# A change to a kernel

A Trainium2 kernel in raw Bass. Each change is traced through the code before it is run; then its result is given, and at the end why.

## The inputs

From the reference program:

~~~python
kernel_name = 'mk_metaformer_d2_conv_nhwc256_r4_c0e1d2'
~~~

The reference program's inputs, by name, type and shape:

~~~text
x: float32 [32, 16, 16, 64]
L0_conv_w1: float32 [3, 3, 64, 64]
L0_conv_b1: float32 [64]
L0_conv_w2: float32 [3, 3, 64, 64]
L0_conv_b2: float32 [64]
L0_ffn_router_w: float32 [8, 64]
L0_ffn_w1: float32 [8, 64, 64]
L0_ffn_b1: float32 [8, 64]
L0_ffn_w2: float32 [8, 64, 64]
L0_ffn_b2: float32 [8, 64]
L1_conv_Wd: float32 [8, 64, 64]
L1_conv_Wc: float32 [64, 512]
L1_conv_bc: float32 [64]
L1_ffn_Wr: float32 [64, 8]
L1_ffn_br: float32 [8]
L1_ffn_W1: float32 [8, 64, 64]
L1_ffn_b1: float32 [8, 64]
L1_ffn_g1: float32 [8, 64]
L1_ffn_be1: float32 [8, 64]
L1_ffn_m1: float32 [8, 64]
L1_ffn_v1: float32 [8, 64]
L1_ffn_W2: float32 [8, 64, 64]
L1_ffn_b2: float32 [8, 64]
L1_ffn_g2: float32 [8, 64]
L1_ffn_be2: float32 [8, 64]
L1_ffn_m2: float32 [8, 64]
L1_ffn_v2: float32 [8, 64]
L1_ffn_Wo: float32 [8, 64, 64]
L1_ffn_bo: float32 [8, 64]
~~~

## The kernel

This version passes the check below. Parts that the changes do not touch are left out, as marked.

~~~python
from contextlib import ExitStack
import concourse.bass as bass
from concourse import mybir
ALU = mybir.AluOpType
ACT = mybir.ActivationFunctionType
AX = mybir.AxisListType
F32 = mybir.dt.float32
F32R = mybir.dt.float32r
P = 128
B, H, W, C = 32, 16, 16, 64
E = 8
T = 4
NP = B // 2
KP = E // 2
CH = P * T
NB = NP // 2
T2 = 2 * T
NG = 4
GP = NP // NG
M = H * W
# ... lines 21 to 26 stand in the diff
ROW = {name: KP * n for n, name in enumerate(VECS)}
ROW_GB1 = KP * len(VECS)
ROW_GB2 = ROW_GB1 + 1
ROW_BC = ROW_GB1 + 2
# ... lines 31 to 33 left out
def wait(eng, sem, value):
    if isinstance(value, int) and value <= 0:
        return
    eng.wait_ge(sem, value)
# ... lines 38 to 41 left out
def metaformer_kernel(nc, a, out):
    ctx = ExitStack()
    with ctx:
        def sb(name, shape, dt=F32):
            return ctx.enter_context(nc.sbuf_tensor(name, shape, dt))
# ... lines 47 to 50 left out
        pair = [ctx.enter_context(nc.psum_tensor(f"pair{i}", [P, 2, 512], F32)) for i in range(4)]
        bank = [pair[i // 2][:, i % 2, :] for i in range(8)]
        x = sb("x", [P, NP, T * C])
        xn = sb("xn", [P, NP, T * C])
# ... lines 55 to 61 stand in the diff
        same_img = sb("same_img", [P, P])
        half_ident = sb("half_ident", [P, C])
        half_mean = sb("half_mean", [P, P])
        sel_f = sb("sel_f", [P, KP, P])
        sel = sb("sel", [P, KP, P], F32R)
        rank = sb("rank", [P, T2 * E])
        neg_half = sb("neg_half", [P, 16])
# ... lines 69 to 76 left out
        b2m = sb("b2m", [T2 * E, T2, C])
# ... lines 78 to 83 left out
        f1f = sb("f1f", [P, E * C])
        f2 = sb("f2", [P, KP, C])
        fo = sb("fo", [P, KP, C])
        fo2 = sb("fo2", [P, E, C])
        bo = sb("bo", [2 * E, C])
        wr = sb("wr", [C, E])
        br = sb("br", [P, E])
        bn1 = sb("bn1", [P, 2, KP])
# ... lines 92 to 108 left out
        Pm = sb("Pm", [P, NP, C + 1])
        Qm = sb("Qm", [P, NP, C + 1])
# ... lines 111 to 115 left out
        gspread = sb("gspread", [P, NP, C])
        xc = sb("xc", [P, T2, C])
        xnb = sb("xnb", [P, 2, T2, C])
        xs = sb("xs", [P, 3, CH])
        scaled = sb("scaled", [P, 2, 2, 2, 2 * P])
        yTs = sb("yTs", [P, CH])
        yTf = sb("yTf", [P, 2, 2 * P])
        one1 = sb("one1", [P, T2 * E])
        m12 = sb("m12", [P, 6, T2])
        tmp, raw1, one2, diff = (bank[7][:, T2 * E * n:T2 * E * (n + 1)] for n in range(4, 8))
        both = sb("both", [P, T2 * E])
        cw = sb("cw", [P, T2 * E])
        cT = sb("cT", [T2 * E, 2, P])
        c_dram = nc.dram_tensor("c_dram", [NB, 2, E, CH], F32)
        xp = sb("xp", [P, 2, PADH, 2, PADW])
        cvs = sb("cvs", [P, 2, 2, 2, P])
        ln_sum = sb("ln_sum", [P, 2, 2, T2])
        ln_var = sb("ln_var", [P, 2, 2, T2])
# ... lines 134 to 139 stand in the diff
        feat = xT_flat[:, 10 * P:12 * P].rearrange("p (j n) -> p j n", n=C)
        featT = xT_flat[0:C, 12 * P:16 * P]
        fl = sb("fl", [P, 4, T, E])
        fm = sb("fm", [P, 4, T])
        whl = sb("whl", [P, T, 2, E], F32R)
        wT = sb("wT", [2 * E, T * P], F32R)
        wspread = ln_x[:, :, :, :, :].rearrange("p s v t c -> p (s v) (t c)").rearrange("p k (u t n) -> p k u t n", u=2, t=T)
        b2sel = sb("b2sel", [P, KP, 2, E])
        u16 = sb("u16", [2 * E, C])
        ctab = sb("ctab", [P, T * C])
        S = sem
# ... lines 151 to 156 left out
        w_hi, router_ready, f2_scaled, b2_sel = (S(n) for n in ("w_hi", "router_ready", "f2_scaled", "b2_sel"))
# ... lines 158 to 232 left out
        ln_normed = [S(f"ln_normed{st}") for st in range(2)]
        ln_last_normed, ln_eps = S("ln_last_normed"), S("ln_eps")
        mix_T = S("mix_T")
        mix_padded = S("mix_padded")
        conv_done = S("conv_done")
        conv_copied = S("conv_copied")
        mix_back_done = S("mix_back_done")
        mix_added = S("mix_added")
        ffn_T = S("ffn_T")
        ffn_T_copied = S("ffn_T_copied")
        batch_sum = S("batch_sum")
        rt_tensor = S("rt_tensor")
        rt_logits = S("rt_logits")
        rt_vector = S("rt_vector")
        rt_scalar = S("rt_scalar")
        rt_exp_table = S("rt_exp_table")
        rt_spread = S("rt_spread")
        rt_copied_vector = S("rt_copied_vector")
        rt_copied_scalar = S("rt_copied_scalar")
        const_added = S("const_added")
        layer1_done = S("layer1_done")
        layer1_relu = S("layer1_relu")
        layer2_done = S("layer2_done")
        layer2_scaled = S("layer2_scaled")
        layer3_done = S("layer3_done")
        ffn_y_copied = S("ffn_y_copied")
        ffn_y_back = S("ffn_y_back")
        ffn_added = S("ffn_added")
# ... lines 261 to 268 left out
        def halves(j):
            return slice(C * j, C * (j + 1))
# ... lines 271 to 276 left out
        def _(sp):
# ... lines 278 to 309 left out
            for half in range(2):
                s = slice(C * half, C * (half + 1))
                sp.dma_start(f1f[s, :].rearrange("p (e h) -> p e h", e=E), a["L1_ffn_W1"].rearrange("e c h -> c e h")).then_inc(w_ffn, 16)
                sp.dma_start(f2[s, :, :], a["L1_ffn_W2"].rearrange("(k two) h o -> two h k o", two=2)[half]).then_inc(w_ffn, 16)
                sp.dma_start(fo[s, :, :], a["L1_ffn_Wo"].rearrange("(k two) h c -> two h k c", two=2)[half]).then_inc(w_ffn, 16)
                sp.dma_start(fo2[s, :, :], a["L1_ffn_Wo"].rearrange("e h c -> h e c")).then_inc(w_ffn, 16)
            for part in range(2):
                sp.dma_start(bo[E * part:E * (part + 1), :], a["L1_ffn_bo"]).then_inc(w_ffn, 16)
            sp.dma_start(wr[:, :], a["L1_ffn_Wr"]).then_inc(w_ffn, 16)
            sp.dma_start(br[:, :], rep(a["L1_ffn_br"].rearrange("(a e) -> a e", a=1), 0, P)).then_inc(w_ffn, 16)
            for b in range(NB):
# ... lines 321 to 323 left out
                for k in range(KP):
                    wait(sp, hidden_scaled, KP * (b - 2) + k + 1)
                    wait(sp, c_spread[k], 32 * b)
                    for th in range(2):
                        sp.dma_start(spread[b % 2][halves(th), 2 * k:2 * k + 2, :, :].rearrange("p e i n -> p (e i n)"),
                                     rep(c_dram.ap()[b, th, 2 * k:2 * k + 2].rearrange("(a e) n -> a (e n)", a=1), 0, C)).then_inc(c_spread[k], 16)
            for b in range(NB):
                sp.wait_ge(ffn_added, b + 1)
                sp.dma_start(o_dram[:, 2 * b:2 * b + 2, :], x[:, 2 * b:2 * b + 2, :]).then_inc(stored, 16)
# ... lines 333 to 346 stand in the diff
            g.memset(neg_half[:, :], -0.5).then_inc(consts, 1)
            g.memset(pos_half[:, :], 0.5).then_inc(consts, 1)
            g.memset(vec_rows[:, :], 0.0).then_inc(zeroed, 1)
            g.memset(b2m[:, :, :], 0.0).then_inc(zeroed, 1)
            g.memset(ident[:, :], 0.0).then_inc(consts, 1)
            g.memset(half_ident[:, :], 0.0).then_inc(consts, 1)
            g.memset(half_mean[:, :], 0.0).then_inc(consts, 1)
# ... lines 354 to 365 left out
            fill(ident[:, :], 1.0, 0, [[-1, P]]).then_inc(consts, 1)
# ... lines 367 to 398 left out
            g.memset(fsum[:, :, :], 0.0).then_inc(consts_v, 1)
# ... lines 400 to 404 left out
            for i, n in enumerate("12"):
                g.tensor_scalar(bn_t[:, 2 * i, :], col("L1_ffn_v" + n), EPS_BN, None, ALU.add).then_inc(bn_step, 1)
            for i in range(2):
                pool.wait_ge(bn_step, i + 1)
                g.tensor_tensor(bn_t[:, 2 * i + 1, :], bn_t[:, 2 * i, :], neg_half[:, 0:KP], ALU.pow).then_inc(bn_pow, 1)
            for i, (n, bn) in enumerate((("1", bn1), ("2", bn2))):
# ... lines 411 to 417 left out
                g.tensor_tensor(bn[:, 1, :], bn_t[:, 2 * i + 1, :], col("L1_ffn_be" + n), ALU.add).then_inc(bn_step, 1)
            pool.wait_ge(bn_step, 10)
            g.tensor_scalar(bn2[:, 2, :], bn2[:, 1, :], -1.0, None, ALU.mult).then_inc(bn_step, 1)
            def moe_x1(b):
# ... lines 422 to 428 left out
                g.tensor_tensor(blk(x, b), blk(x, b), blk(xn, b), ALU.add).then_inc(x1_ready, 1)
            def moe_rstd(b):
# ... lines 431 to 434 left out
                g.tensor_scalar(veps[:, 0:T2], mv[:, 0:T2, 1], EPS_T, None, ALU.add).then_inc(moe_var_eps, 1)
                pool.wait_ge(moe_var_eps, b + 1)
                wait(pool, moe_normed, b)
                g.tensor_tensor(rstd[:, 0:T2], veps[:, 0:T2], neg_half[:, 0:T2], ALU.pow).then_inc(moe_rstd_ready, 1)
# ... lines 439 to 444 left out
            def moe_mult(b):
# ... lines 446 to 451 left out
                g.tensor_tensor(xnb[:, b % 2].rearrange("p (t i) c -> p t i c", i=2), xc[:, :, :].rearrange("p (i t) c -> p t i c", i=2),
                                rep(rstd[:, 0:T2].rearrange("p (i t o) -> p t i o", i=2, o=1), 3, C), ALU.mult).then_inc(moe_normed, 1)
            def moe_resid(b):
# ... lines 455 to 458 left out
                g.tensor_tensor(xb, xb, xnb[:, b % 2].rearrange("p (t i) c -> p t i c", i=2), ALU.add).then_inc(moe_residual, 1)
# ... lines 460 to 480 left out
            def ln_scale(st, b):
                pool.wait_ge(ln_var_ready[st], b + 1)
                wait(pool, ln_normed[st], b - 1)
                g.tensor_tensor(ln_rstd[:, st, b % 2, :], ln_var[:, st, b % 2, :], neg_half[:, 0:T2], ALU.pow).then_inc(ln_rstd_ready[st], 1)
            def ffn_normed(b):
# ... lines 486 to 489 left out
                g.tensor_tensor(ln_x[:, 1, b % 2].rearrange("p (t i) c -> p t i c", i=2), xc_, rs_, ALU.mult).then_inc(ln_normed[1], 1)
                if b < NB - 2:
                    pool.wait_ge(ln_normed[1], b + 1)
                    g.tensor_tensor(fsum[:, :, :], fsum[:, :, :], ln_x[:, 1, b % 2], ALU.add).then_inc(batch_sum, 1)
            for st in range(2):
                g.memset(ln_sq[st][:, :, C:C + 1], EPS_T if st else EPS_C).then_inc(ln_eps, 1)
            ln_scale(0, 0)
            ln_scale(0, 1)
            ln_scale(0, 2)
            for b in range(NB + 1):
                if b + 3 < NB:
# ... lines 501 to 507 stand in the diff
            with g.Fori(0, NB) as b:
                g.tensor_tensor(x[:, bass.ds(2 * b, 2), :], x[:, bass.ds(2 * b, 2), :], ct, ALU.add).then_inc(const_added, 1)
        @block.vector
        def _(dve):
# ... lines 512 to 514 left out
            v.memset(Pm[:, :, C:C + 1], 1.0).then_inc(ones_set, 1)
            v.memset(b2sel[:, :, :, :], 0.0).then_inc(own_zero, 1)
# ... lines 517 to 527 left out
            def tok_aggr(gr):
# ... lines 529 to 535 left out
                v.tensor_scalar(quarter_var[:, gr % 2, :], mv2[:, gr % 2, :, 1], EPS_C, 0.25, ALU.add, ALU.mult).then_inc(tok_quarter_var, 1)
            def tok_chain(gr, first=0):
# ... lines 538 to 545 left out
                v.tensor_tensor(twice_std[:, u, :], var_over[:, u, :], half_std[:, u, :], ALU.add).then_inc(tok_twice_std, 1)
# ... lines 547 to 561 left out
            def traces(gr):
                gs = group(gr)
                dve.wait_ge(trace_done, gr + 1)
                v.tensor_reduce(trace[:, gs], bank[gr][:, COL_TRACE:COL_TRACE + 16].rearrange("p (i t) -> p i t", t=T), AX.X,
                                ALU.add).then_inc(trace_ready, 1)
# ... lines 567 to 569 left out
            def normal(gr):
                dve.wait_ge(rtrace_ready, gr + 1)
                dve.wait_ge(gram_done, gr + 1)
                v.tensor_tensor(Pm[:, group(gr), 0:C], state(gr, C), over(rtrace[:, group(gr)], GP), ALU.mult).then_inc(A_ready, 1)
            def take_q(gr, k):
                n = C + 1 if k % 2 else C
                dve.wait_ge(ns_square[gr], k + 1)
                v.scalar_tensor_tensor(out=Qm[:, group(gr), 0:n], in0=state(gr, n), scalar=-THIRD[k], in1=Pm[:, group(gr), 0:n],
                                       op0=ALU.mult, op1=ALU.add).then_inc(ns_q[gr], 1)
                if k == 0:
                    v.tensor_copy(Qm[:, group(gr), C:C + 1], state(gr, C + 1)[:, :, C:C + 1]).then_inc(ns_q[gr], 1)
            def take_p(gr, k):
                n = C if k % 2 else C + 1
                dve.wait_ge(ns_cube[gr], k + 1)
                v.scalar_tensor_tensor(out=Pm[:, group(gr), 0:n], in0=state(gr, n), scalar=-THIRD[k], in1=Qm[:, group(gr), 0:n],
                                       op0=ALU.mult, op1=ALU.add).then_inc(ns_p[gr], 1)
            def apply_third(gr):
                gs = group(gr)
                dve.wait_ge(third_vec, gr + 1)
                v.scalar_tensor_tensor(out=cvec[:, gs], in0=bank[gr][:, COL_THIRD:COL_THIRD + GP], scalar=-THIRD[ROUNDS], in1=Qm[:, gs, C],
                                       op0=ALU.mult, op1=ALU.add).then_inc(third_applied, 1)
# ... lines 591 to 635 left out
            def route(b, part, ahead=NB):
# ... lines 637 to 644 left out
                if part == 0:
# ... lines 646 to 661 left out
                    v.scalar_tensor_tensor(out=tmp, in0=one1[:, :], scalar=-3.0e38, in1=lg, op0=ALU.mult, op1=ALU.add).then_inc(route_step, 1)
# ... lines 663 to 669 left out
                if part == 1:
# ... lines 671 to 680 left out
                    TT(both[:, :], one1[:, :], one2, ALU.add).then_inc(route_step, 1)
                if part == 2:
# ... lines 683 to 687 left out
                    TT(cw[:, :], diff, both[:, :], ALU.add).then_inc(route_step, 1)
            def moe_add(b):
# ... lines 690 to 692 left out
                v.tensor_tensor(xb, xb, bank[7 if b == NB - 1 else 6], ALU.add).then_inc(moe_added, 1)
            def moe_scale(b, k):
# ... lines 695 to 698 left out
                v.tensor_tensor(scaled[:, N % 2].rearrange("p u i n -> p i u n"),
                                pair[N % 2][:, :, :].rearrange("p i (u n) -> p i u n", u=2),
                                spread[b % 2][:, 2 * k:2 * k + 2, :, :].rearrange("p u i n -> p i u n"), ALU.mult).then_inc(hidden_scaled, 1)
            def ln_start(st, b):
                if st:
                    dve.wait_ge(mix_added, b + 1)
                else:
                    dve.wait_ge(moe_added, b + 1)
                v.tensor_reduce(ln_sum[:, st, b % 2, :], blk(x, b), AX.X, ALU.add).then_inc(ln_summed[st], 1)
                dve.wait_ge(ln_summed[st], b + 1)
                wait(dve, ln_squared[st], b - 1)
                wait(dve, ln_normed[st], b - 1)
                v.scalar_tensor_tensor(out=ln_c[:, st, b % 2], in0=over(ln_sum[:, st, b % 2, :], T2), scalar=-1.0 / C, in1=blk(x, b),
                                       op0=ALU.mult, op1=ALU.add).then_inc(ln_centred[st], 1)
            def ln_vars(st, b):
                dve.wait_ge(ln_squared[st], b + 1)
                dve.wait_ge(ln_eps, st + 1)
                wait(dve, ln_rstd_ready[st], b - 1)
                v.tensor_reduce(ln_var[:, st, b % 2, :], ln_sq[st], AX.X, ALU.add).then_inc(ln_var_ready[st], 1)
# ... lines 718 to 723 stand in the diff
                                ALU.mult).then_inc(ln_last_normed if st else ln_normed[0], 1)
            def mix_add(b):
                dve.wait_ge(mix_back_done, b + 1)
                xb = x[:, 2 * b:2 * b + 2, :].rearrange("p i n -> p (i n)")
                v.tensor_tensor(xb, xb, bank[7], ALU.add).then_inc(mix_added, 1)
            def scale_f2():
                dve.wait_ge(s2_spread, 1)
                dve.wait_ge(w_ffn, W_FFN)
                for j in range(2):
                    s2 = bank[6][halves(j), :].rearrange("p (k n) -> p k n", n=P)[:, :, halves(j)]
                    v.tensor_tensor(f2[halves(j), :, :], f2[halves(j), :, :], s2, ALU.mult).then_inc(f2_scaled, 1)
            def x1_gated(b):
                dve.wait_ge(gate_ready, 1)
                gx = blk(xn, 0).rearrange("p (i t) c -> p i t c", t=T)
                gb = rep(gate[:, 0:2, :].rearrange("p i (o c) -> p i o c", o=1), 2, T)
                v.tensor_tensor(gx, gx, gb, ALU.mult).then_inc(first_x1, 1)
            def x1_added(b):
                dve.wait_ge(first_x1, 1)
                v.tensor_tensor(blk(x, 0), blk(x, 0), blk(xn, 0), ALU.add).then_inc(first_x1, 1)
# ... lines 743 to 818 left out
            for half in range(2):
                flat = b2sel[halves(half), :, :, :].rearrange("p k s e -> p (k s e)")
                step = 2 * E + 2
                for part in range(2):
                    first = E * part + half
                    v.tensor_copy(flat[:, first:first + (KP - 1) * step + 1:step], bn2[halves(half), 1, :]).then_inc(b2_sel, 1)
            for half in range(2):
                for two in range(2):
                    v.tensor_copy(neg_shift2[halves(half), :, two], bn2[halves(two), 2, :]).then_inc(neg_shift_dup, 1)
# ... lines 828 to 854 left out
            ln_vars(0, 0)
            moe_scale(b, 1)
            ln_start(0, 1)
            ln_mult(0, 0)
            moe_scale(b, 2)
            moe_add(b - 1)
            ln_vars(0, 1)
            moe_scale(b, 3)
            ln_start(0, 2)
# ... lines 864 to 869 stand in the diff
                if b + 2 < NB:
                    ln_mult(0, b + 2)
                if 1 <= b <= NB:
                    mix_add(b - 1)
# ... lines 874 to 893 stand in the diff
            rstep(R_SUB, v.tensor_tensor(fl[:, 1], fl[:, 0], over(fm[:, 0, :], T, E), ALU.subtract))
            dve.wait_ge(rt_scalar, 1)
            rstep(R_SUM, v.tensor_reduce(fm[:, 1, :], fl[:, 2], AX.X, ALU.add))
            dve.wait_ge(rt_vector, R_SUM)
            rstep(R_REC, v.reciprocal(fm[:, 2, :], fm[:, 1, :]))
            dve.wait_ge(rt_vector, R_REC)
            rstep(R_W, v.tensor_tensor(fl[:, 3], fl[:, 2], over(fm[:, 2, :], T, E), ALU.mult))
            dve.wait_ge(rt_vector, R_W)
            rstep(R_WH, v.tensor_copy(whl[:, :, 0, :], fl[:, 3]))
            dve.wait_ge(rt_vector, R_WH)
# ... lines 904 to 910 stand in the diff
                wait(dve, layer3_done, n - 1)
                if k % 2:
                    dve.wait_ge(rt_copied_scalar, k // 2 + 1)
                else:
                    dve.wait_ge(rt_copied_vector, k // 2 + 1)
                for u in range(2):
                    h = pair_of("layer2", n)[:, u, :].rearrange("p (j n) -> p j n", j=2)
                    w = rep(wspread[:, k, u].rearrange("p (o t) n -> p o (t n)", o=1), 1, 2)
                    v.scalar_tensor_tensor(out=hid2[:, n % 2, u, :].rearrange("p (j n) -> p j n", j=2), in0=h,
                                           scalar=neg_shift2[:, k, u:u + 1], in1=w, op0=ALU.max, op1=ALU.mult).then_inc(layer2_scaled, 1)
            def ffn_add(b):
# ... lines 922 to 924 left out
                v.tensor_tensor(xb, xb, pair_of("back", b)[:, 0, :], ALU.add).then_inc(ffn_added, 1)
            spread_in(0)
            dve.wait_ge(neg_shift_dup, 4)
# ... lines 928 to 934 stand in the diff
                    ffn_add(n // KP - 1)
            ffn_add(NB - 1)
        @block.scalar
        def _(act_e):
# ... lines 939 to 943 left out
            def tok_norm(gr):
                act_e.wait_ge(tok_bias_ready, gr + 1)
                xg = x[:, group(gr), :].rearrange("p i (t c) -> p (i t) c", c=C)
                ng = xn[:, group(gr), :].rearrange("p i (t c) -> p (i t) c", c=C)
                for t in range(SCALAR_SLOTS):
                    last = s.activation(ng[:, t, :], xg[:, t, :], ACT.Identity, scale=tok_rstd[:, gr % 2, t:t + 1],
                                        bias=tok_bias[:, gr % 2, t:t + 1])
                last.then_inc(tok_normed_scalar, 1)
            def rows_copy(gr):
                wait(act_e, gram_done, gr - 1)
                for c in range(2):
                    act_e.wait_ge(rows_T, 2 * gr + c + 1)
                    s.activation(xT[:, gr % 2, c, :], bank[4 + c][:, :], ACT.Copy).then_inc(rows_T_copied, 1)
            def gate_relu(gr):
                act_e.wait_ge(conv1_done, gr + 1)
                act_e.wait_ge(cols_ready, 1)
                s.activation(g1[:, group(gr)], bank[gr][:, COL_C1:COL_C1 + GP], ACT.Relu, bias=cols[:, ROW_GB1:ROW_GB1 + 1]).then_inc(conv1_relu, 1)
            def gate_tanh(gr):
                act_e.wait_ge(conv2_done, gr + 1)
                act_e.wait_ge(cols_ready, 2)
                s.activation(g2[:, group(gr)], bank[gr][:, COL_C2:COL_C2 + GP], ACT.Tanh, scale=0.5, bias=half_gb2[:, 0:1]).then_inc(conv2_tanh, 1)
            def gate_out(gr):
                act_e.wait_ge(gate_in_psum, gr + 1)
                s.activation(gate[:, group(gr), :].rearrange("p i c -> p (i c)"), bank[4 + gr % 2][:, 0:GP * C], ACT.Copy).then_inc(gate_ready, 1)
# ... lines 968 to 975 left out
            s.activation(cols[:, :], bank[7][:, 0:NROWS], ACT.Copy).then_inc(cols_ready, 1)
            act_e.wait_ge(cols_ready, 1)
            s.activation(half_gb2[:, :], cols[:, ROW_GB2:ROW_GB2 + 1], ACT.Copy, scale=0.5).then_inc(cols_ready, 1)
# ... lines 979 to 981 left out
            s.activation(wdT[:, :, 0, :], bank[6][0:C, :].rearrange("p (d c) -> p d c", d=8), ACT.Copy).then_inc(conv_wTs, 1)
            rows_copy(2)
            tok_norm(3)
            s.activation(wdT[:, :, 1, :], bank[6][0:C, :].rearrange("p (d c) -> p d c", d=8), ACT.Copy).then_inc(conv_wTs, 1)
            rows_copy(3)
            act_e.wait_ge(conv_wT, 2)
            s.activation(wcT[:, :, :].rearrange("p d c -> p (d c)"), bank[7][0:C, :], ACT.Copy).then_inc(conv_wTs, 1)
            act_e.wait_ge(consts_v, 2)
            for i in range(2):
                s.activation(router[halves(i), i, :], cols[halves(i), ROW_ROUTER:ROW_B1], ACT.Copy).then_inc(router_ready, 1)
            act_e.wait_ge(consts, 24)
            s.activation(sel[:, :, :], sel_f[:, :, :], ACT.Copy).then_inc(w_hi, 1)
# ... lines 994 to 1000 left out
            s.activation(vconv[:, :, :], bank[7][:, :].rearrange("p (d o) -> p d o", d=8), ACT.Copy).then_inc(conv_vs, 1)
            def evac_x(b):
                act_e.wait_ge(tok_T, b + 1)
                wait(act_e, hidden_done, KP * (b - 2))
                s.activation(xs[:, b % 3, :], bank[6], ACT.Copy).then_inc(tok_T_copied, 1)
            def tanh(b):
                act_e.wait_ge(route_step, 16 * b + 8)
                wait(act_e, route_step, 16 * (b - 1) + 15)
                s.activation(m12[:, 5, :], m12[:, 4, :], ACT.Tanh, scale=0.5).then_inc(route_tanh, 1)
            def c_copy(b):
# ... lines 1011 to 1013 left out
                s.activation(cT[:, b % 2, :], bank[7][0:T2 * E, P:2 * P], ACT.Copy, scale=0.5).then_inc(c_copied, 1)
            def evac_y(b):
                act_e.wait_ge(second_done, KP * (b + 1))
                wait(act_e, moe_y_back, b)
                s.activation(yTs[:, :].rearrange("p (h n) -> p h n", h=2), pair[2][:, :, 0:2 * P], ACT.Copy).then_inc(moe_y_copied, 1)
# ... lines 1019 to 1025 left out
            def ln_square(st, b):
                act_e.wait_ge(ln_centred[st], b + 1)
                wait(act_e, ln_var_ready[st], b)
                s.activation(ln_sq[st][:, :, 0:C], ln_c[:, st, b % 2], ACT.Square, scale=0.125).then_inc(ln_squared[st], 1)
            def mix_pad(b):
                act_e.wait_ge(mix_T, b + 1)
                wait(act_e, conv_done, b - 1)
                src = bank[6][:, :].rearrange("p (t i r w) -> p i r w t", t=T, i=2, r=H)
                for j in range(2):
                    dst = xp[:, b % 2, 1:H + 1, j, 1:W + 1].rearrange("p r (w t) -> p r w t", t=T)
                    last = s.activation(dst, src[:, j], ACT.Copy)
                last.then_inc(mix_padded, 1)
            def mix_bias(b):
                act_e.wait_ge(conv_done, b + 1)
                wait(act_e, mix_back_done, b - 1)
                for i in range(2):
                    src = pair[2 * (b % 2)][:, i, 0:2 * P].rearrange("p (r j q u) -> p u j r q", r=H, j=2, u=2)
                    for u in range(2):
                        last = s.activation(cvs[:, b % 2, i, u, :].rearrange("p (j r q) -> p j r q", j=2, r=H), src[:, u], ACT.Identity,
                                            bias=cols[:, ROW_BC:ROW_BC + 1])
                last.then_inc(conv_copied, 1)
            def ffn_in(b):
                act_e.wait_ge(ffn_T, b + 1)
                s.activation(xs_ffn[:, b, :], bank[2 + b % 2][:, :], ACT.Copy).then_inc(ffn_T_copied, 1)
# ... lines 1050 to 1059 left out
            for b in range(NB):
# ... lines 1061 to 1065 left out
                if b == NB - 1:
                    ln_square(0, 0)
# ... lines 1068 to 1073 left out
                if b == NB - 1:
                    ln_square(0, 1)
                gelu(b, 3)
                if b + 2 < NB:
                    tanh(b + 2)
            act_e.wait_ge(consts_v, 1)
# ... lines 1080 to 1122 stand in the diff
            t = nc.tensor
            def traces(gr):
                pe.wait_ge(tok_share, gr + 1)
                t.matmul(bank[gr][:, COL_TRACE:COL_TRACE + 16], same_img[:, :], share[:, gr % 2, :], start=True, stop=True).then_inc(trace_done, 1)
            def rows_out(gr):
                pe.wait_ge(tok_normed_scalar, gr + 1)
                pe.wait_ge(tok_normed_pool, gr + 1)
                for c in range(2):
                    wait(pe, rows_T_copied, 2 * (gr - 1) + c + 1)
                    for i in range(GP):
                        last = t.transpose(bank[4 + c][:, P * i:P * (i + 1)], xn[:, GP * gr + i, P * c:P * (c + 1)], ident[:, :])
# ... lines 1134 to 1195 left out
            t.transpose(bank[7][:, 0:NROWS], vec_rows[:, :], ident[0:NROWS, 0:NROWS]).then_inc(vecs_ready, 1)
# ... lines 1197 to 1282 left out
            def moe_c(b):
                pe.wait_ge(route_step, 16 * (b + 1))
                t.transpose(bank[7][0:T2 * E, P:2 * P], cw[:, :], ident[:, :]).then_inc(c_T, 1)
# ... lines 1286 to 1320 left out
            def moe_back(b):
# ... lines 1322 to 1326 left out
                for j in range(T):
                    last = t.transpose(o[:, j], yTs[:, P * j:P * (j + 1)], ident[:, :])
                last.then_inc(moe_y_back, 1)
            def mix_x(b):
                pe.wait_ge(ln_normed[0], b + 1)
                wait(pe, mix_padded, b)
                if b == 0:
                    pe.wait_ge(moe_added, NB - 1)
                for j in range(T):
# ... lines 1336 to 1346 stand in the diff
                last.then_inc(ffn_T, 1)
            def mix_conv(b):
                pe.wait_ge(mix_padded, b + 1)
                wait(pe, conv_copied, b - 1)
                if b == 1:
                    pe.wait_ge(moe_added, NB)
                rows = [xp[halves(i), b % 2].rearrange("p r j w -> p (r j) w") for i in range(2)]
                for d, (dx, dy) in enumerate(DIRECTIONS):
                    for i in range(2):
                        src = rows[i][:, 2 * (1 - dy):2 * (1 - dy + H), 1 - dx:1 - dx + W].rearrange("p a (q h u) -> p h a q u", h=2, u=2)
                        for half in range(2):
                            last = t.matmul(pair[2 * (b % 2)][halves(half), i, 0:2 * P], vconv[halves(i), d, :], src[:, half],
                                            start=(d == 0), stop=(d == 7))
                last.then_inc(conv_done, 1)
            def mix_back(b):
                pe.wait_ge(conv_copied, b + 1)
                wait(pe, mix_added, b)
                o = bank[7].rearrange("p (i h u c) -> p i u h c", i=2, h=2, u=2)
                for i in range(2):
                    for u in range(2):
                        last = t.transpose(o[:, i, u], cvs[:, b % 2, i, u, :], ident[:, :])
                last.then_inc(mix_back_done, 1)
# ... lines 1369 to 1405 left out
                moe_second(b, 1)
            mix_x(0)
            moe_second(NB - 1, 2)
            moe_second(NB - 1, 3)
# ... lines 1410 to 1459 stand in the diff
                        for half in range(2):
                            last = t.matmul(pair[2][halves(half), r, 0:2 * P], fo2[halves(r), 2 * k + u, :],
                                            hid2[halves(r), n % 2, u, :].rearrange("p (j h u n) -> p h u j n", j=2, h=2, u=2)[:, half],
                                            start=(k == 0 and u == 0), stop=(k == KP - 1 and u == 1))
                last.then_inc(layer3_done, 1)
            def ffn_back(b):
                pe.wait_ge(ffn_y_copied, b + 1)
                pe.wait_ge(layer2_scaled, 2 * min(KP * b + KP + 1, KP * NB))
                o = pair_of("back", b)[:, 0, :].rearrange("p (r h j c) -> p r j h c", r=2, h=2, j=2)
                for r in range(2):
# ... lines 1470 to 1533 stand in the diff
_INS = ['x', 'L0_conv_w1', 'L0_conv_b1', 'L0_conv_w2', 'L0_conv_b2', 'L0_ffn_router_w', 'L0_ffn_w1', 'L0_ffn_b1',
        'L0_ffn_w2', 'L0_ffn_b2', 'L1_conv_Wd', 'L1_conv_Wc', 'L1_conv_bc', 'L1_ffn_Wr', 'L1_ffn_br', 'L1_ffn_W1',
        'L1_ffn_b1', 'L1_ffn_g1', 'L1_ffn_be1', 'L1_ffn_m1', 'L1_ffn_v1', 'L1_ffn_W2', 'L1_ffn_b2', 'L1_ffn_g2',
        'L1_ffn_be2', 'L1_ffn_m2', 'L1_ffn_v2', 'L1_ffn_Wo', 'L1_ffn_bo']
_OUTS = [((32, 16, 16, 64), 'float32')]
def kernel(**inputs):
# ... lines 1540 to 1550 left out
    for i, (shape, dtype) in enumerate(_OUTS):
        dt = _mybir.dt.from_np(_np.dtype(dtype))
        outs.append(nc.dram_tensor(f"out_{i}_dram", shape, dt, kind="ExternalOutput").ap())
# ... lines 1554 to 1557 left out
~~~

## The check

Each version is built for the chip and then run in the instruction-level simulator with its race detector on. The run must end, and the outputs must be finite and agree with the reference within bounds. A version can fail by a data race, a semaphore race, a deadlock, NaN or inf, wrong values, a read of memory that it has not written, or a refusal by the build. The simulator fills memory that was never written with NaN and refuses most reads of bytes that still belong to an earlier tile. The race detector takes semaphore waits and drains, with what follows from them, as order. Queue order serves between TensorE's matmuls and transposes, except in the row-tile case below; on another engine it does not order a compute instruction's write after an earlier compute instruction's read, whatever the distance. It also counts as data races, when nothing orders them, two engines on one PSUM bank and 32-partition quadrant, reads included; two matmuls from different row tiles of one tiling mode into one bank and quadrant; and two Pool instructions in which different Q7 cores both read or both write the same 16 partitions, the cores being counted from each operand's start partition. A wait on an engine's compute instruction covers its earlier compute instructions. Most reads of SBUF or PSUM bytes last written under another tensor's name are refused, padding included.

## Change 1, to the kernel above

~~~diff
--- before.py
+++ after.py
@@ -21,6 +21,7 @@
 PADH, PADW = H + 2, W + 2
 EPS_C, EPS_T, EPS_BN = 1e-6, 1e-5, 1e-3
 ROUNDS = 3
+AHEAD = 12
 DIRECTIONS = [(0, -1), (1, -1), (1, 0), (1, 1), (0, 1), (-1, 1), (-1, 0), (-1, -1)]
 VECS = ["L1_ffn_b1", "L1_ffn_g1", "L1_ffn_be1", "L1_ffn_m1", "L1_ffn_v1",
         "L1_ffn_b2", "L1_ffn_g2", "L1_ffn_be2", "L1_ffn_m2", "L1_ffn_v2"]
@@ -55,7 +56,7 @@
         gate = sb("gate", [P, NP, C])
         xs_ffn = sb("xs_ffn", [P, NB, CH])
         hid = sb("hid", [P, 2, 2, 2, CH])
-        hid1, hid2 = hid[:, 0], hid[:, 1]
+        hid2 = hid[:, 1]
         spread = [xs_ffn[:, :, :].rearrange("p e n -> p (e n)").rearrange("p (e i n) -> p e i n", e=E, i=2),
                   hid[:, :, :, :, :].rearrange("p a b c n -> p (a b c n)").rearrange("p (e i n) -> p e i n", e=E, i=2)]
         ident = sb("ident", [P, P])
@@ -134,6 +135,14 @@
         ln_rstd = sb("ln_rstd", [P, 2, 2, T2])
         ln_c = sb("ln_c", [P, 2, 2, T2, C])
         ln_x = sb("ln_x", [P, 2, 2, T2, C])
+        hid1_more = sb("hid1_more", [P, 2, 2 * CH])
+        wide = [hid[:, 0, n, :, :].rearrange("p c n -> p (c n)") for n in range(2)]
+        wide += [xn[:, 4 * n:4 * n + 4, :].rearrange("p i n -> p (i n)") for n in range(4)]
+        wide += [t[:, :, :].rearrange("p i c -> p (i c)")[:, 0:2 * CH] for t in (gate, gspread, Pm, Qm)]
+        wide += [scaled[:, n].rearrange("p u i n -> p (u i n)") for n in range(2)]
+        wide += [hid1_more[:, n, :] for n in range(2)]
+        hid1 = [w.rearrange("p (r n) -> p r n", r=2) for w in wide]
+        SLOTS = len(hid1)
         xT_flat = xT[:, :, :, :].rearrange("p g c n -> p (g c n)")
         ln_sq = [xT_flat[:, T2 * (C + 1) * st:T2 * (C + 1) * (st + 1)].rearrange("p (t c) -> p t c", c=C + 1) for st in range(2)]
         fsum = sb("fsum", [P, T2, C])
@@ -333,14 +342,18 @@
             sp.wait_ge(stored, 16 * NB)
         R_U16, R_FEAT, R_FEATT, R_LOG, R_MAX, R_SUB, R_SUM, R_REC, R_W, R_WH, R_WL, R_CTAB = range(1, 13)
         W_GATE, W_VEC, W_MOE, W_CONV, W_FFN = 64, 16 * (len(VECS) + 10), 16 * 12, 48, 16 * 12
+        products = []
+        for n in range(KP * NB):
+            if n + AHEAD < KP * NB:
+                products.append(("layer1", n + AHEAD))
+            products.append(("layer2", n))
+            if n > KP and n % KP == 1:
+                products.append(("back", n // KP - 1))
+        products.append(("back", NB - 1))
+        place = {key: (0, 1, 3)[at % 3] for at, key in enumerate(products)}
+        place.update({("layer1", n): (0, 2)[n % 2] for n in range(AHEAD)})
         def pair_of(product, n):
-            if product == "layer1":
-                at = 2 * n - 1 + max(0, (n - 3) // 4) if n else 0
-            elif product == "layer2":
-                at = 2 * n + 2 + max(0, (n - 2) // 4)
-            else:
-                at = 9 * n + 13
-            return pair[(3, 1, 0)[at % 3]]
+            return pair[place[product, n]]
         @block.gpsimd
         def _(pool):
             g = nc.gpsimd
@@ -501,7 +514,7 @@
                     ln_scale(0, b + 3)
                 if b >= 1:
                     ln_scale(1, b - 1)
-                if 1 <= b < NB:
+                if 1 <= b < NB - 1:
                     ffn_normed(b - 1)
             pool.wait_ge(rt_vector, R_CTAB)
             ct = rep(ctab[:, :].rearrange("p (o n) -> p o n", o=1), 1, 2)
@@ -718,6 +731,8 @@
             def ln_mult(st, b):
                 dve.wait_ge(ln_rstd_ready[st], b + 1)
                 wait(dve, ffn_T if st else mix_T, b - 1)
+                if st:
+                    dve.wait_ge(batch_sum, b - 1)
                 xc_ = ln_c[:, st, b % 2].rearrange("p (i t) c -> p t i c", i=2)
                 rs_ = rep(ln_rstd[:, st, b % 2, :].rearrange("p (i t o) -> p t i o", i=2, o=1), 3, C)
                 v.tensor_tensor(ln_x[:, st, b % 2].rearrange("p (t i) c -> p t i c", i=2), xc_, rs_,
@@ -864,6 +879,10 @@
             ln_mult(0, 1)
             moe_add(b)
             ln_vars(0, 2)
+            def rstep(n, ins):
+                ins.then_inc(rt_vector, 1)
+            dve.wait_ge(rt_tensor, 1)
+            rstep(R_U16, v.tensor_tensor(u16[:, :], bank[3][0:2 * E, 0:C], bo[:, :], ALU.add))
             for b in range(NB + 1):
                 if b + 3 < NB:
                     ln_start(0, b + 3)
@@ -874,20 +893,21 @@
                     ln_start(1, b - 1)
                 if b + 3 < NB:
                     ln_vars(0, b + 3)
-                if 1 <= b <= NB:
-                    ln_vars(1, b - 1)
+                if 1 <= b < NB:
+                    if b < NB - 1:
+                        ln_vars(1, b - 1)
+                elif b == NB:
+                    ln_vars(1, NB - 2)
+                    ln_vars(1, NB - 1)
+            ln_mult(1, NB - 2)
             ln_mult(1, NB - 1)
-            def rstep(n, ins):
-                ins.then_inc(rt_vector, 1)
-            dve.wait_ge(rt_tensor, 1)
-            rstep(R_U16, v.tensor_tensor(u16[:, :], bank[4][0:2 * E, 0:C], bo[:, :], ALU.add))
             dve.wait_ge(rt_tensor, 2)
-            rstep(R_FEAT, v.tensor_copy(feat[:, :, :].rearrange("p t c -> p (t c)"), bank[0][:, 0:T * C]))
+            rstep(R_FEAT, v.tensor_copy(feat[:, :, :].rearrange("p t c -> p (t c)"), bank[6][:, 0:T * C]))
             dve.wait_ge(rt_tensor, 3)
-            rstep(R_FEATT, v.tensor_copy(featT[:, :], bank[1][0:C, :]))
+            rstep(R_FEATT, v.tensor_copy(featT[:, :], bank[7][0:C, :]))
             dve.wait_ge(rt_logits, 1)
             brb = rep(br[:, :].rearrange("p (o e) -> p o e", o=1), 1, T)
-            rstep(R_LOG, v.tensor_tensor(fl[:, 0], bank[0][:, 0:T * E].rearrange("p (t e) -> p t e", t=T), brb, ALU.add))
+            rstep(R_LOG, v.tensor_tensor(fl[:, 0], bank[6][:, 0:T * E].rearrange("p (t e) -> p t e", t=T), brb, ALU.add))
             dve.wait_ge(rt_vector, R_LOG)
             rstep(R_MAX, v.tensor_reduce(fm[:, 0, :], fl[:, 0], AX.X, ALU.max))
             dve.wait_ge(rt_vector, R_MAX)
@@ -904,7 +924,7 @@
             rstep(R_WL, v.tensor_tensor(whl[:, :, 1, :], fl[:, 3], whl[:, :, 0, :].bitcast(F32), ALU.subtract))
             def spread_in(k):
                 dve.wait_ge(rt_spread, k + 1)
-                v.tensor_copy(wspread[:, k].rearrange("p u t n -> p (u t n)"), bank[4][:, :]).then_inc(rt_copied_vector, 1)
+                v.tensor_copy(wspread[:, k].rearrange("p u t n -> p (u t n)"), bank[6][:, :]).then_inc(rt_copied_vector, 1)
             def ffn_scale(n):
                 k = n % KP
                 dve.wait_ge(layer2_done, n + 1)
@@ -928,7 +948,7 @@
             ffn_scale(0)
             spread_in(2)
             dve.wait_ge(rt_tensor, 5)
-            rstep(R_CTAB, v.tensor_copy(ctab[:, :], bank[4][:, 0:T * C]))
+            rstep(R_CTAB, v.tensor_copy(ctab[:, :], bank[6][:, 0:T * C]))
             for n in range(1, KP * NB):
                 ffn_scale(n)
                 if n > KP and n % KP == 1:
@@ -1080,43 +1100,58 @@
             mix_pad(0)
             evac_y(NB - 1)
             ln_square(0, 2)
-            for b in range(NB + 3):
-                if b + 1 < NB:
-                    mix_pad(b + 1)
-                if b + 3 < NB:
-                    ln_square(0, b + 3)
-                if b < NB:
-                    mix_bias(b)
-                if 1 <= b < NB + 1:
-                    ln_square(1, b - 1)
-                if b == NB - 1:
-                    s.activation(fm[:, 3, :], neg_half[:, 0:T], ACT.Exp).then_inc(rt_exp_table, 1)
-                if b >= 3:
-                    ffn_in(b - 3)
             def first_relu(n):
                 k = n % KP
                 act_e.wait_ge(layer1_done, n + 1)
-                wait(act_e, layer2_done, n - 1)
-                s.activation(hid1[:, n % 2, :, :], pair_of("layer1", n)[:, :, :], ACT.Relu, scale=bn1[:, 0, k:k + 1],
+                wait(act_e, layer2_done, n - SLOTS + 1)
+                s.activation(hid1[n % SLOTS], pair_of("layer1", n)[:, :, :], ACT.Relu, scale=bn1[:, 0, k:k + 1],
                              bias=bn1[:, 1, k:k + 1]).then_inc(layer1_relu, 1)
             def evac_f(b):
                 act_e.wait_ge(layer3_done, KP * (b + 1))
                 wait(act_e, ffn_y_back, b)
                 s.activation(yTf[:, :, :], pair[2][:, :, 0:2 * P], ACT.Copy).then_inc(ffn_y_copied, 1)
+            for b in range(NB):
+                if b + 1 < NB:
+                    mix_pad(b + 1)
+                if b + 3 < NB:
+                    ln_square(0, b + 3)
+                mix_bias(b)
+                if 1 <= b < NB - 1:
+                    ln_square(1, b - 1)
+                if b >= 3:
+                    ffn_in(b - 3)
             act_e.wait_ge(bn_step, 11)
             first_relu(0)
+            ln_square(1, NB - 2)
+            ffn_in(NB - 3)
+            ln_square(1, NB - 1)
+            first_relu(1)
+            first_relu(2)
+            s.activation(fm[:, 3, :], neg_half[:, 0:T], ACT.Exp).then_inc(rt_exp_table, 1)
+            first_relu(3)
+            ffn_in(NB - 2)
+            first_relu(4)
+            first_relu(5)
+            first_relu(6)
+            ffn_in(NB - 1)
+            first_relu(7)
             act_e.wait_ge(rt_vector, R_SUB)
             s.activation(fl[:, 2], fl[:, 1], ACT.Exp).then_inc(rt_scalar, 1)
-            first_relu(1)
+            first_relu(8)
+            first_relu(9)
             act_e.wait_ge(rt_tensor, 4)
-            s.activation(wT[:, :], bank[1][0:2 * E, :], ACT.Copy).then_inc(rt_scalar, 1)
-            for i in range(2):
-                act_e.wait_ge(rt_spread, 2 * i + 2)
-                s.activation(wspread[:, 2 * i + 1].rearrange("p u t n -> p (u t n)"), bank[5][:, :], ACT.Copy).then_inc(rt_copied_scalar, 1)
-            for n in range(2, KP * NB):
-                first_relu(n)
+            s.activation(wT[:, :], bank[7][0:2 * E, :], ACT.Copy).then_inc(rt_scalar, 1)
+            first_relu(10)
+            act_e.wait_ge(rt_spread, 2)
+            s.activation(wspread[:, 1].rearrange("p u t n -> p (u t n)"), bank[7][:, :], ACT.Copy).then_inc(rt_copied_scalar, 1)
+            first_relu(11)
+            act_e.wait_ge(rt_spread, 4)
+            s.activation(wspread[:, 3].rearrange("p u t n -> p (u t n)"), bank[7][:, :], ACT.Copy).then_inc(rt_copied_scalar, 1)
+            for n in range(KP * NB):
                 if n > KP and n % KP == 1:
                     evac_f(n // KP - 1)
+                if n + AHEAD < KP * NB:
+                    first_relu(n + AHEAD)
             evac_f(NB - 1)
         @block.tensor
         def _(pe):
@@ -1336,11 +1371,13 @@
                     last = t.transpose(bank[6][:, P * j:P * (j + 1)], ln_x[:, 0, b % 2, 2 * j:2 * j + 2, :].rearrange("p i c -> p (i c)"), ident[:, :])
                 last.then_inc(mix_T, 1)
             def ffn_x(b):
-                if b < NB - 1:
+                if b < NB - 2:
                     pe.wait_ge(ln_normed[1], b + 1)
                 else:
-                    pe.wait_ge(ln_last_normed, 1)
+                    pe.wait_ge(ln_last_normed, b - NB + 3)
                 wait(pe, ffn_T_copied, b - 1)
+                if b == 1:
+                    pe.wait_ge(rt_vector, R_U16)
                 o = bank[2 + b % 2].rearrange("p (j t n) -> p t j n", j=2, t=T)
                 for j in range(T):
                     last = t.transpose(o[:, j], ln_x[:, 1, b % 2, 2 * j:2 * j + 2, :].rearrange("p i c -> p (i c)"), ident[:, :])
@@ -1410,50 +1447,65 @@
             moe_back(NB - 1)
             pe.wait_ge(hidden_gelu, 8 * NB)
             pe.wait_ge(hidden_scaled, KP * NB)
-            for b in range(NB + 1):
+            pe.wait_ge(b2_sel, 4)
+            for k in range(KP):
+                last = t.matmul(bank[3][0:2 * E, 0:C], b2sel[:, k, :, :].rearrange("p s e -> p (s e)"), fo[:, k, :],
+                                start=(k == 0), stop=(k == KP - 1))
+            last.then_inc(rt_tensor, 1)
+            for b in range(NB):
                 if b + 1 < NB:
                     mix_x(b + 1)
-                if b < NB:
-                    mix_conv(b)
+                mix_conv(b)
                 if b >= 1:
                     mix_back(b - 1)
                 if b >= 3:
                     ffn_x(b - 3)
-            pe.wait_ge(b2_sel, 4)
-            for k in range(KP):
-                last = t.matmul(bank[4][0:2 * E, 0:C], b2sel[:, k, :, :].rearrange("p s e -> p (s e)"), fo[:, k, :],
-                                start=(k == 0), stop=(k == KP - 1))
-            last.then_inc(rt_tensor, 1)
-            def ffn1(n):
-                b, k = n // KP, n % KP
+            def ffn1(m):
+                b, k, n = m // KP, m % KP, m - AHEAD
                 if k == 0:
                     pe.wait_ge(ffn_T_copied, b + 1)
-                if n > KP and k == 0:
-                    pe.wait_ge(ffn_added, b - 1)
-                elif n > KP and k == 3:
-                    pe.wait_ge(layer1_relu, n)
+                if m < 2:
+                    pe.wait_ge(conv_copied, NB - 1 + m)
+                elif n <= 0:
+                    pe.wait_ge(layer1_relu, m - 1)
+                elif n == 1:
+                    pe.wait_ge(rt_vector, R_CTAB)
+                    pe.wait_ge(rt_copied_scalar, 2)
+                elif n > KP + 1 and n % KP == 2:
+                    pe.wait_ge(layer1_relu, m)
+                elif n > KP + 1 and n % KP == 3:
+                    pe.wait_ge(ffn_added, n // KP)
                 else:
-                    wait(pe, layer2_scaled, 2 * (n - 2))
+                    pe.wait_ge(layer2_scaled, 2 * (n - 1))
                 for r in range(2):
                     for u in range(2):
                         e = 2 * k + u
-                        last = t.matmul(pair_of("layer1", n)[halves(u), r, :], f1f[halves(r), C * e:C * (e + 1)], xs_ffn[halves(r), b, :],
+                        last = t.matmul(pair_of("layer1", m)[halves(u), r, :], f1f[halves(r), C * e:C * (e + 1)], xs_ffn[halves(r), b, :],
                                         start=True, stop=True)
                 last.then_inc(layer1_done, 1)
             def ffn2(n):
                 k = n % KP
                 pe.wait_ge(layer1_relu, n + 1)
-                if n > KP and k == 2:
+                if n == 0:
+                    pe.wait_ge(ffn_T_copied, NB)
+                else:
+                    pe.wait_ge(layer1_relu, min(n + AHEAD, KP * NB))
+                if n > KP + 1 and n % KP == 2:
                     pe.wait_ge(layer2_scaled, 2 * n)
+                elif n + AHEAD >= KP * NB:
+                    pe.wait_ge(layer2_scaled, 2 * (n - 1))
+                    pe.wait_ge(ffn_added, (n - 2) // KP - 1)
                 for u in range(2):
                     for r in range(2):
-                        last = t.matmul(pair_of("layer2", n)[halves(r), u, :], f2[halves(u), k, :], hid1[halves(u), n % 2, r, :],
+                        last = t.matmul(pair_of("layer2", n)[halves(r), u, :], f2[halves(u), k, :], hid1[n % SLOTS][halves(u), r, :],
                                         start=True, stop=True)
                 last.then_inc(layer2_done, 1)
             def ffn3(n):
                 b, k = n // KP, n % KP
-                if k == 0:
-                    wait(pe, ffn_y_copied, b)
+                if n == 0:
+                    pe.wait_ge(layer1_relu, AHEAD)
+                elif k == 0:
+                    pe.wait_ge(ffn_y_copied, b)
                 pe.wait_ge(layer2_scaled, 2 * n + 2)
                 for u in range(2):
                     for r in range(2):
@@ -1470,64 +1522,73 @@
                     for j in range(2):
                         last = t.transpose(o[:, r, j], yTf[:, r, P * j:P * (j + 1)], ident[:, :])
                 last.then_inc(ffn_y_back, 1)
-            pe.wait_ge(batch_sum, NB - 2)
-            for q in range(2):
-                t.matmul(bank[0][:, 0:T * C], half_mean[:, :], fsum[:, q:T2:2, :],
-                         start=(q == 0), stop=False)
-            for b in (NB - 2, NB - 1):
-                if b == NB - 1:
-                    pe.wait_ge(ln_last_normed, 1)
-                else:
-                    pe.wait_ge(ln_normed[1], b + 1)
+            def batch_mean(b):
                 for q in range(2):
-                    last = t.matmul(bank[0][:, 0:T * C], half_mean[:, :], ln_x[:, 1, b % 2, q:T2:2, :],
-                                    start=False, stop=(b == NB - 1 and q == 1))
-            last.then_inc(rt_tensor, 1)
-            ffn_x(NB - 2)
-            pe.wait_ge(rt_vector, R_FEAT)
-            for j in range(T):
-                last = t.transpose(bank[1][0:C, P * j:P * (j + 1)], feat[:, j, :], ident[:, :])
-            last.then_inc(rt_tensor, 1)
-            ffn_x(NB - 1)
-            ffn1(0)
-            pe.wait_ge(rt_vector, R_FEATT)
-            for j in range(T):
-                last = t.matmul(bank[0][:, E * j:E * (j + 1)], featT[:, P * j:P * (j + 1)], wr[:, :], start=True, stop=True)
-            last.then_inc(rt_logits, 1)
-            pe.wait_ge(ffn_T_copied, NB)
-            ffn1(1)
-            pe.wait_ge(rt_vector, R_WL)
-            for j in range(T):
-                last = t.transpose(bank[1][0:2 * E, P * j:P * (j + 1)], whl[:, j, :, :].rearrange("p s e -> p (s e)").bitcast(F32), ident[:, :])
-            last.then_inc(rt_tensor, 1)
+                    last = t.matmul(bank[6][:, 0:T * C], half_mean[:, :], fsum[:, q:T2:2, :] if b is None else ln_x[:, 1, b % 2, q:T2:2, :],
+                                    start=(b is None and q == 0), stop=(b == NB - 1 and q == 1))
+                return last
             def weights_out(k):
                 for u in range(2):
                     one = rep(sel[0:2 * E, k, C * u:C * u + 1], 1, P)
-                    last = t.matmul(bank[4 + k % 2][:, 2 * P * u:2 * P * (u + 1)], one, wT[:, :].rearrange("p (t n) -> p t n", t=T)[:, :, 0:C],
+                    last = t.matmul(bank[6 + k % 2][:, 2 * P * u:2 * P * (u + 1)], one, wT[:, :].rearrange("p (t n) -> p t n", t=T)[:, :, 0:C],
                                     start=True, stop=True)
                 last.then_inc(rt_spread, 1)
+            ffn1(0)
+            mix_back(NB - 1)
+            ffn1(1)
+            ffn_x(NB - 3)
+            ffn1(2)
+            pe.wait_ge(mix_padded, NB)
+            pe.wait_ge(batch_sum, NB - 2)
+            batch_mean(None)
+            ffn1(3)
+            pe.wait_ge(ln_last_normed, 1)
+            batch_mean(NB - 2)
+            ffn_x(NB - 2)
+            ffn1(4)
+            ffn1(5)
+            pe.wait_ge(ln_last_normed, 2)
+            batch_mean(NB - 1).then_inc(rt_tensor, 1)
+            ffn1(6)
+            pe.wait_ge(rt_vector, R_FEAT)
+            pe.wait_ge(mix_added, NB)
+            for j in range(T):
+                last = t.transpose(bank[7][0:C, P * j:P * (j + 1)], feat[:, j, :], ident[:, :])
+            last.then_inc(rt_tensor, 1)
+            ffn_x(NB - 1)
+            ffn1(7)
+            pe.wait_ge(rt_vector, R_FEATT)
+            for j in range(T):
+                last = t.matmul(bank[6][:, E * j:E * (j + 1)], featT[:, P * j:P * (j + 1)], wr[:, :], start=True, stop=True)
+            last.then_inc(rt_logits, 1)
+            ffn1(8)
+            ffn1(9)
+            pe.wait_ge(rt_vector, R_WL)
+            for j in range(T):
+                last = t.transpose(bank[7][0:2 * E, P * j:P * (j + 1)], whl[:, j, :, :].rearrange("p s e -> p (s e)").bitcast(F32), ident[:, :])
+            last.then_inc(rt_tensor, 1)
+            ffn1(10)
             pe.wait_ge(rt_scalar, 2)
             weights_out(0)
             weights_out(1)
             pe.wait_ge(f2_scaled, 2)
+            ffn1(11)
             ffn2(0)
             pe.wait_ge(rt_copied_vector, 1)
             weights_out(2)
             pe.wait_ge(rt_copied_scalar, 1)
             weights_out(3)
+            ffn1(AHEAD)
             pe.wait_ge(rt_copied_vector, 2)
             for j in range(T):
-                last = t.matmul(bank[4][:, C * j:C * (j + 1)], wT[:, P * j:P * (j + 1)].bitcast(F32), u16[:, :], start=True, stop=True)
+                last = t.matmul(bank[6][:, C * j:C * (j + 1)], wT[:, P * j:P * (j + 1)].bitcast(F32), u16[:, :], start=True, stop=True)
             last.then_inc(rt_tensor, 1)
             for n in range(1, KP * NB):
-                if n + 1 < KP * NB:
-                    ffn1(n + 1)
+                if n + AHEAD < KP * NB:
+                    ffn1(n + AHEAD)
                 ffn2(n)
                 if n > KP and n % KP == 1:
                     ffn_back(n // KP - 1)
-                if n == 1:
-                    pe.wait_ge(rt_vector, R_CTAB)
-                    pe.wait_ge(rt_copied_scalar, 2)
                 ffn3(n - 1)
             ffn3(KP * NB - 1)
             ffn_back(NB - 1)
~~~

### Trace

**1. Hunks.** Constants: NB=8, KP=4, CH=512, NP=16, AHEAD=12.
- `hid1` becomes a list of views of `hid[:,0]`, `xn`, `gate`, `gspread`, `Pm`, `Qm`, `scaled` and the new `hid1_more`; SLOTS = 2+4+4+2+2 = 14.
- `place`: layer1 0..11 alternate pair0/pair2; later products rotate over pairs 0, 1, 3.
- Pool: `ffn_normed` runs for blocks 0..5 only.
- Vector: `ln_mult` gains a `batch_sum` wait; R_U16 moves ahead of the loop and reads bank[3]; `ln_vars(1,6)` and `ln_vars(1,7)` both run at b=8; router banks move to 6 and 7.
- Scalar: the loop is cut to 8 trips; relus 0..11 are interleaved with `ln_square(1,6)`, `ln_square(1,7)` and `ffn_in(5..7)`.
- Tensor: the `b2sel` matmul moves early into bank[3]; new waits in `ffn_x`, `ffn1`, `ffn2`, `ffn3`; the tail is reordered.

**2. Slot shapes.** Each slot needs 2·CH = 1024 elements. `xn` gives 4×256, `gate` 16×64, `Pm` 16×65 = 1040 cut to 1024, and `scaled[:, n]` 2·2·256. All fit. Each view keeps its tensor's name. `hid1_more` adds 8 KiB per partition; the total cannot be formed.

**3. Does layer norm 1 deadlock?** The vector order from b=7 is `mix_add(6)`, `ln_start(1,6)`, then at b=8 `mix_add(7)`, `ln_start(1,7)`, `ln_vars(1,6)`, `ln_vars(1,7)`.
- `ln_start(1,7)` needs `ln_squared[1]>=6` and `ln_normed[1]>=6`; Pool reaches 6 with `ffn_normed(5)` at b=6.
- `ln_square(1,6)` needs `ln_centred[1]>=7` and `ln_var_ready[1]>=6`, both met by b=7.
- `ln_square(1,7)` needs `ln_var_ready[1]>=7`, from `ln_vars(1,6)`, which follows `mix_add(7)`. That needs `mix_back(7)`, which on TensorE follows only `ffn1(0)` (`conv_copied>=7`, `ffn_T_copied>=1`).
- `first_relu(0)` needs `ffn1(0)`. `ffn_in(5)` needs `ffn_x(5)`, after `ffn1(1)`, which needs `conv_copied>=8` from the Scalar loop.
No cycle forms.

**4. `ln_mult(1,6)` and `ln_mult(1,7)`.** They write `ln_x[:,1,0]` and `ln_x[:,1,1]`. They wait `ffn_T>=5` and `>=6` (`ffn_x(4)`, `ffn_x(5)`) and `batch_sum>=5` and `>=6`. Both earlier readers are covered. `ln_scale(1,7)` needs `ln_normed[1]>=6`, which holds, and writes the other `ln_rstd` slot from the one `ln_mult(1,6)` reads. `ffn_x(6)` and `ffn_x(7)` wait `ln_last_normed` 1 and 2. The `ln_mult(0,·)` calls end at block 7, so `batch_sum` is waited on only for st=1.

**5. bank[3] for `u16`.** The matmul follows `pe.wait_ge(hidden_scaled, KP * NB)`, which covers the `moe_scale` reads of pair[1]. The next writer, `ffn_x(1)`, waits `rt_vector>=R_U16`. R_U16 stands after `moe_add(7)` on Vector; the matmul needs only `moe_back(7)`, gelu, `hidden_scaled` and `b2_sel`, none behind R_U16. `bo` and `fo` need `w_ffn`; the call of `scale_f2` and TensorE's `f2_scaled` wait ahead of this matmul are left out.

**6. Early layer1 in pairs 0 and 2.** `mix_conv(6)` uses pair0 and `mix_conv(7)` pair2. `ffn1(0)` waits `conv_copied>=7`, `ffn1(1)` `>=8`. For m=2..12, `layer1_relu>=m-1` covers relu(m−2) on the same pair; layer1(12) sits in pair0 after layer1(10). TensorE against Scalar: `ffn1(4)` needs `ffn_in(1)`; `ffn_in(6)` precedes relu4 and `ffn_x(6)` precedes `ffn1(4)`; `ffn_x(7)` needs `ffn_T_copied>=6` and precedes `ffn1(7)`, while `ffn_in(7)` precedes relu7. The orders match.

**7. Banks 6 and 7.**
- `batch_mean(None)` follows `mix_padded>=8`, the last Scalar read of bank 6. No other matmul writes bank 6 inside the open group.
- The `feat` transpose waits `mix_added>=8`.
- The logits wait R_FEATT, which covers R_FEAT. The `whl` transpose and `weights_out(0)` follow R_WL, which covers R_LOG.
- `weights_out(1)` follows `rt_scalar>=2`; `weights_out(2)`, `(3)` and the ctab matmul wait for their copies.
- `wspread` overwrites `ln_x` after `rt_spread`, later on TensorE than `ffn_x(7)` and `batch_mean(7)`.

**8. The rotation.** Positions: L1(12)=0→pair0, L2(0)=1→pair1, L1(13)=2→pair3, L2(1)=3→pair0, L1(14)=4→pair1. Each product reuses the pair from three positions earlier.
- L2(0), banks 2 and 3: `ffn_T_copied>=8`.
- L1(13): R_CTAB and `rt_copied_scalar>=2`.
- L2(n) after L1(n+11): `layer1_relu>=n+12`.
- L1(n+12) after L2(n−2): `layer2_scaled>=2(n-1)`.
- L1(17)=10, L2(5)=11, back(0)=12, L1(18)=13, L2(6)=14, L1(19)=15. back(0) follows L2(4) and waits `layer2_scaled>=10`. L1(18) waits `layer1_relu>=18`. L2(6) waits 12. L1(19) waits `ffn_added>=1`.
- Tail: L2(18), L1(31), L2(19), L2(20), L2(21), back(4), L2(22), L2(23), L2(24), L2(25), back(5). L2(20) waits 38 for L2(18); L2(21) has `layer1_relu>=32`; L2(24) needs `ffn_added>=5` but waits only (22//4)−1 = 4.

**9. Is L2(24) against `ffn_add(4)` a race?** It also waits `layer2_scaled>=46`, from `ffn_scale(22)`. On Vector, `ffn_add(4)` comes right after `ffn_scale(21)`, so it is an earlier instruction of that engine, and the wait covers it. L2(28) against `ffn_add(5)` closes through `ffn_scale(26)`. back(7) follows L2(30), two products after back(6)... corrected: the order is L2(29), back(6), L2(30), L2(31), back(7), so back(7) reuses back(6)'s pair; `layer2_scaled>=64` covers `ffn_add(6)`, issued after `ffn_scale(29)`.

**10. Steady-state cycles.** `evac_f(0)` precedes relu17 and needs `ffn3(3)`, issued at n=4. `ffn2(6)` needs `ffn_scale(5)`, which needs `layer3_done>=4`. `ffn1(19)` needs `ffn_add(0)`, after back(0). `ffn3(0)` waits relu 11, pair2's last reader. relu(m) waits `layer2_done>=m-13` for slot m−14. All resolve.

**11. Old readers of the new slots.** The relus follow `layer1_done`, hence TensorE's MoE work and `hidden_scaled>=32`, so `hid`, `scaled` and TensorE readers are ordered. The Pool readers of `xn` precede `ffn_normed`, which reaches TensorE through `ln_normed[1]`. Vector readers precede `mix_add`, likewise chained. Row tiles in `ffn1` and `ffn2` still write separate banks.

**12. Exp warm-up.** It writes `fm[:,3]`, which no printed line reads.

**13. Weighing.** No printed line yields a deadlock, race or unwritten read. The riskiest new access is L2(24) overwriting back(4)'s pair, closed by `pe.wait_ge(layer2_scaled, 2 * (n - 1))`. The open points are SBUF space and the unprinted `scale_f2` call and `f2_scaled` wait. The forecast is a pass.

Verdict before the run: it passes the check (chance of passing: 76 in 100).

### Result

The version passed the check. It also gave the right result on a Trainium2 chip.

## Why change 1 passed

A near version failed with a data race:

~~~text
PsumBankConflict: PSUM bank conflict (core 0): PE WRITE(pair0) and the earlier Activation READ(pair0) both use PSUM bank 0, partitions 0-31, and nothing orders them: the earlier instruction is Activation instruction #282 and engine PE is only synchronized with Activation instructions through #281.
Prior Instruction I-2507 : ACT Activation wait:S[layer2_done]>=18 out=[dt.float32@xn_set+1024:[[4096, 128], [1, 1024]]] in=[dt.float32@pair0_set:[[1024, 128], [1, 1024]], dt.float32@bn1_set+7:[[8, 128], [1, 1]], dt.float32@bn1_set+3:[[8, 128], [1, 1]], 0] func=ActivationFunctionType.Relu  update:S[layer1_relu]++1
[cut]
~~~

From that version to this one:

~~~diff
--- before.py
+++ after.py
@@ -1489,6 +1489,6 @@
                 if n == 0:
                     pe.wait_ge(ffn_T_copied, NB)
-                elif n + AHEAD < KP * NB:
-                    pe.wait_ge(layer1_relu, n + AHEAD)
+                else:
+                    pe.wait_ge(layer1_relu, min(n + AHEAD, KP * NB))
                 if n > KP + 1 and n % KP == 2:
                     pe.wait_ge(layer2_scaled, 2 * n)
~~~

The weak place is the tail of the PSUM rotation, where layer1 products stop. `place` gives each product the pair used three positions earlier. Layer1(31) is at position 2·19+4 = 42, which is pair0. Layer2(19), (20) and (21) follow at 43, 44 and 45, so `ffn2(21)` overwrites pair0, which `first_relu(31)` reads. The line that orders them is `pe.wait_ge(layer1_relu, min(n + AHEAD, KP * NB))`: from n = 20 on it waits for all 32 relus.

The near version waited only under `elif n + AHEAD < KP * NB`. Its last such wait was `ffn2(19)` at 31, which covers relu 30; `ffn2(21)` itself waited only for 22. The message fits. I-2507 waits `layer2_done>=18`, and n − 14 + 1 = 18 gives n = 31. Slot 31 % 14 = 3 is `xn` at +1024, and the input is pair0. PE was synchronized through #281, one short of #282. The message as cut does not name the writer; by `place`, the next TensorE write to pair0 after `ffn1(31)` is `ffn2(21)`.

The deciding rule is in the message: two engines on one bank and quadrant need an order. The Trainium skill page "PSUM — Partial Sum Buffer" states that such overlap raises a collision error and can corrupt the read. The near version on a chip: not run.

The trace in hindsight. Step 8 decided it: it ran the rotation into the tail and noted "L2(21) has `layer1_relu>=32`", the wait the near version lacked. It gave that one clause, and step 13 ranked L2(24) as riskiest instead; that closure through `layer2_scaled>=46` holds on recount. Step 9 corrected its own order of back(7) in place. Step 4 is right that `batch_sum` is waited on only for st=1, but the reason is the guard `if st:`, not where the `ln_mult(0,·)` calls end. Step 5 (`moe_add(7)`, the `scale_f2` call and the `f2_scaled` wait) and step 11 (earlier readers of `xn`, `gate`, `gspread`, `Pm`, `Qm`) rested on left-out lines. The result settles the open doubts: SBUF space suffices, and the race detector found the `bo` and `fo` reads and the reused slots ordered.

To carry over. When PSUM pairs rotate over an interleaved list of products and one kind of product ends early, list the tail positions by hand and check that each writer waits for the reader of the product that last held its pair. A wait guarded by the same condition that ends the early product can drop out before that product's last read.
